# Double-buffering the PSUM target of the query transposes over bank pairs 6/7 and 0/1 in both attention preparation loops

A Trainium2 kernel in raw Bass, reviewed for correctness before it was run.

## The reference

~~~python
import numpy as np
import jax
import jax.numpy as jnp
def _softmax(x, axis=-1):
    return jax.nn.softmax(x, axis=axis)
def _gelu(x):
    return jax.nn.gelu(x, approximate=True)
def _silu(x):
    return jax.nn.silu(x)
def _sigmoid(x):
    return jax.nn.sigmoid(x)
def _layernorm(x, axis=-1, eps=1e-05):
    m = jnp.mean(x, axis=axis, keepdims=True)
    v = jnp.var(x, axis=axis, keepdims=True)
    return (x - m) / jnp.sqrt(v + eps)
def _scatter_add(tgt, idx, src, axis=0):
    return tgt.at[idx].add(src)
def _segment_sum(src, seg, n):
    return jax.ops.segment_sum(src, seg, n)
kernel_name = 'mk_decoder_preln_d1_seqx_r4_8e9115'
def setup_inputs(seed: int=0):
    np.random.seed(seed)
    _w = jnp.asarray
    def _rec_inputs():
        import jax
        import jax.numpy as jnp
        _rk = jax.random.key(seed)
        x = -0.0002928 + 1 * jax.random.normal(jax.random.fold_in(_rk, 1), (2, 1024, 256), jnp.float32)
        _lenS = 1024 - jax.random.randint(jax.random.fold_in(_rk, 7), (2,), 0, max(1, 1024 // 4) + 1, jnp.int32)
        _lenS2 = 77 - jax.random.randint(jax.random.fold_in(_rk, 8), (2,), 0, max(1, 77 // 4) + 1, jnp.int32)
        _ctx_1024P = jax.random.normal(jax.random.fold_in(_rk, 11), (2, 16, 256), jnp.float32)
        _ctx_1024c = jax.random.dirichlet(jax.random.fold_in(_rk, 511), 0.3 * jnp.ones((16,), jnp.float32), (2, 77))
        _ctx_1024t = jnp.einsum('bsk,bkd->bsd', _ctx_1024c, _ctx_1024P)
        _ctx_1024t = _ctx_1024t * jax.lax.rsqrt(jnp.mean(jnp.square(_ctx_1024t)) + 1e-12) * 0.953939
        ctx_1024 = -1.39393e-06 + 0.999914 * (_ctx_1024t + 0.3 * jax.random.normal(jax.random.fold_in(_rk, 611), (2, 77, 256), jnp.float32))
        return (x, ctx_1024)
    x, ctx_1024 = _rec_inputs()
    def _L0_attn_setup():
        import jax, jax.numpy as jnp
        import numpy as np
        N_EMBD = 256
        N_HEAD = 16
        HEAD_DIM = N_EMBD // N_HEAD
        LATENT_DIM = N_EMBD // 2
        B, T = (4, 512)
        key = jax.random.key(seed)
        ks = jax.random.split(key, 5)
        def init(k, fan_in, fan_out):
            bound = 1.0 / np.sqrt(fan_in)
            return jax.random.uniform(k, (fan_in, fan_out), jnp.float32, -bound, bound)
        return {'x': jax.random.normal(ks[0], (B, T, N_EMBD), jnp.float32), 'Wc_down': init(ks[1], N_EMBD, LATENT_DIM), 'Wq_up': init(ks[2], LATENT_DIM, N_EMBD), 'Wkv_up': init(ks[3], LATENT_DIM, 2 * HEAD_DIM), 'Wc_proj': init(ks[4], N_EMBD, N_EMBD)}
    _L0_attn_all = _L0_attn_setup()
    _L0_attn_in = {k: v for k, v in _L0_attn_all.items() if k in ('Wc_down', 'Wq_up', 'Wkv_up', 'Wc_proj')}
    del _L0_attn_all
    def _L0_xattn_setup():
        import jax, jax.numpy as jnp
        import numpy as np
        DIM = 256
        HEADS = 16
        HEAD_DIM = DIM // HEADS
        SCALE = HEAD_DIM ** (-0.5)
        B, N, S = (2, 512, 512)
        def _slice_head(x, W_qkv, b_qkv, idx):
            b, l, _ = x.shape
            qkv = (x @ W_qkv + b_qkv).reshape(b, l, 3, HEADS, HEAD_DIM)
            return jnp.transpose(qkv[:, :, idx], (0, 2, 1, 3))
        key = jax.random.key(seed)
        ks = jax.random.split(key, 5)
        return {'query': jax.random.normal(ks[0], (B, N, DIM), dtype=jnp.float32), 'key': jax.random.normal(ks[1], (B, S, DIM), dtype=jnp.float32), 'value': jax.random.normal(ks[2], (B, S, DIM), dtype=jnp.float32), 'W_qkv': jax.random.normal(ks[3], (DIM, 3 * DIM), dtype=jnp.float32) * DIM ** (-0.5), 'b_qkv': jnp.zeros((3 * DIM,), dtype=jnp.float32), 'W_out': jax.random.normal(ks[4], (DIM, DIM), dtype=jnp.float32) * DIM ** (-0.5), 'b_out': jnp.zeros((DIM,), dtype=jnp.float32)}
    _L0_xattn_all = _L0_xattn_setup()
    _L0_xattn_in = {k: v for k, v in _L0_xattn_all.items() if k in ('W_qkv', 'b_qkv', 'W_out', 'b_out')}
    del _L0_xattn_all
    def _L0_ffn_setup():
        import jax, jax.numpy as jnp
        import numpy as np
        B, S, D, E, F = (2, 256, 256, 14, 512)
        key = jax.random.key(seed)
        k0, k1, k2, k3 = jax.random.split(key, 4)
        h = jax.random.normal(k0, (B, S, D), jnp.float32)
        gate_w = jax.random.normal(k1, (E, D), jnp.float32) * 0.02
        w1 = jax.random.normal(k2, (E, D, F), jnp.float32) * (1.0 / np.sqrt(D).astype(np.float32))
        b1 = jnp.zeros((E, F), jnp.float32)
        w2 = jax.random.normal(k3, (E, F, D), jnp.float32) * (1.0 / np.sqrt(F).astype(np.float32))
        b2 = jnp.zeros((E, D), jnp.float32)
        return {'h': h, 'gate_w': gate_w, 'w1': w1, 'b1': b1, 'w2': w2, 'b2': b2}
    _L0_ffn_all = _L0_ffn_setup()
    _L0_ffn_in = {k: v for k, v in _L0_ffn_all.items() if k in ('gate_w', 'w1', 'b1', 'w2', 'b2')}
    del _L0_ffn_all
    return {'x': x, 'ctx_1024': ctx_1024, 'L0_attn_Wc_down': _L0_attn_in['Wc_down'], 'L0_attn_Wq_up': _L0_attn_in['Wq_up'], 'L0_attn_Wkv_up': _L0_attn_in['Wkv_up'], 'L0_attn_Wc_proj': _L0_attn_in['Wc_proj'], 'L0_xattn_W_qkv': _L0_xattn_in['W_qkv'], 'L0_xattn_b_qkv': _L0_xattn_in['b_qkv'], 'L0_xattn_W_out': _L0_xattn_in['W_out'], 'L0_xattn_b_out': _L0_xattn_in['b_out'], 'L0_ffn_gate_w': _L0_ffn_in['gate_w'], 'L0_ffn_w1': _L0_ffn_in['w1'], 'L0_ffn_b1': _L0_ffn_in['b1'], 'L0_ffn_w2': _L0_ffn_in['w2'], 'L0_ffn_b2': _L0_ffn_in['b2']}
def reference(x, ctx_1024, L0_attn_Wc_down, L0_attn_Wq_up, L0_attn_Wkv_up, L0_attn_Wc_proj, L0_xattn_W_qkv, L0_xattn_b_qkv, L0_xattn_W_out, L0_xattn_b_out, L0_ffn_gate_w, L0_ffn_w1, L0_ffn_b1, L0_ffn_w2, L0_ffn_b2):
    import jax
    import jax.numpy as jnp
    def _L0_attn_ref(x, Wc_down, Wq_up, Wkv_up, Wc_proj):
        import jax, jax.numpy as jnp
        import numpy as np
        N_EMBD = 256
        N_HEAD = 16
        HEAD_DIM = N_EMBD // N_HEAD
        LATENT_DIM = N_EMBD // 2
        B, T = (4, 512)
        Bsz, Tlen, C = x.shape
        latent = x @ Wc_down
        q = (latent @ Wq_up).reshape(Bsz, Tlen, N_HEAD, HEAD_DIM)
        kv = latent @ Wkv_up
        k, v = (kv[..., :HEAD_DIM], kv[..., HEAD_DIM:])
        scale = 1.0 / np.sqrt(HEAD_DIM)
        att = jnp.einsum('bthd,bsd->bhts', q, k) * scale
        causal = jnp.tril(jnp.ones((Tlen, Tlen), dtype=bool))
        att = jnp.where(causal[None, None], att, -jnp.inf)
        att = jax.nn.softmax(att, axis=-1)
        y = jnp.einsum('bhts,bsd->bthd', att, v).reshape(Bsz, Tlen, C)
        return y @ Wc_proj
    def _L0_xattn_ref(query, key, value, W_qkv, b_qkv, W_out, b_out):
        import jax, jax.numpy as jnp
        import numpy as np
        DIM = 256
        HEADS = 16
        HEAD_DIM = DIM // HEADS
        SCALE = HEAD_DIM ** (-0.5)
        B, N, S = (2, 512, 512)
        def _slice_head(x, W_qkv, b_qkv, idx):
            b, l, _ = x.shape
            qkv = (x @ W_qkv + b_qkv).reshape(b, l, 3, HEADS, HEAD_DIM)
            return jnp.transpose(qkv[:, :, idx], (0, 2, 1, 3))
        q = _slice_head(query, W_qkv, b_qkv, 0)
        k = _slice_head(key, W_qkv, b_qkv, 1)
        v = _slice_head(value, W_qkv, b_qkv, 2)
        attn = jnp.einsum('bhnd,bhsd->bhns', q, k) * SCALE
        attn = jax.nn.softmax(attn, axis=-1)
        out = jnp.einsum('bhns,bhsd->bhnd', attn, v)
        out = jnp.transpose(out, (0, 2, 1, 3)).reshape(query.shape[0], query.shape[1], DIM)
        return out @ W_out + b_out
    def _L0_ffn_ref(h, gate_w, w1, b1, w2, b2):
        import jax, jax.numpy as jnp
        import numpy as np
        B, S, D, E, F = (2, 256, 256, 14, 512)
        Bb, Ss, Dd = h.shape
        x = h.reshape(Bb * Ss, Dd)
        logits = x @ gate_w.T
        probs = jax.nn.softmax(logits, axis=-1)
        top2_p, top2_i = jax.lax.top_k(probs, 2)
        w = top2_p / jnp.maximum(top2_p.sum(-1, keepdims=True), 1e-10)
        hh = jnp.einsum('nd,edf->nef', x, w1) + b1
        hh = jax.nn.gelu(hh, approximate=False)
        all_out = jnp.einsum('nef,efd->ned', hh, w2) + b2
        n = jnp.arange(x.shape[0])
        out0 = all_out[n, top2_i[:, 0]]
        out1 = all_out[n, top2_i[:, 1]]
        moe_out = w[:, 0:1] * out0 + w[:, 1:2] * out1
        result = jnp.clip(x + moe_out, -100.0, 100.0).reshape(Bb, Ss, Dd)
        return result
    x = x + _L0_attn_ref(_layernorm(x, axis=-1), L0_attn_Wc_down, L0_attn_Wq_up, L0_attn_Wkv_up, L0_attn_Wc_proj)
    x = x + _L0_xattn_ref(_layernorm(x, axis=-1), ctx_1024, ctx_1024, L0_xattn_W_qkv, L0_xattn_b_qkv, L0_xattn_W_out, L0_xattn_b_out)
    x = x + _L0_ffn_ref(_layernorm(x, axis=-1), L0_ffn_gate_w, L0_ffn_w1, L0_ffn_b1, L0_ffn_w2, L0_ffn_b2)
    return x
_drawn_inputs = setup_inputs
def setup_inputs(seed=0):
    import zlib
    import numpy as np
    out = dict(_drawn_inputs(seed))
    spreads = {'L0_xattn_b_qkv': (0.0, 0.1),
     'L0_xattn_b_out': (0.0, 0.1),
     'L0_ffn_b1': (0.0, 0.355),
     'L0_ffn_b2': (0.0, 0.1)}
    factors = {'L0_attn_Wq_up': 6.48}
    for name, (base, spread) in spreads.items():
        noise = np.random.default_rng([zlib.crc32(name.encode()), seed]).standard_normal(out[name].shape)
        drawn = base * np.exp(spread * noise) if base else spread * noise
        out[name] = jnp.asarray(drawn.astype(out[name].dtype))
    for name, factor in factors.items():
        out[name] = (out[name] * factor).astype(out[name].dtype)
    return out
~~~

## The kernel before

This version passed the check below.

Parts that the change does not touch are left out, as marked.

~~~python
from contextlib import ExitStack
import concourse.bass as bass
from concourse import mybir
ALU = mybir.AluOpType
ACT = mybir.ActivationFunctionType
BF16 = mybir.dt.bfloat16
F16 = mybir.dt.float16
U32 = mybir.dt.uint32
I32 = mybir.dt.int32
F32 = mybir.dt.float32
AX_X = mybir.AxisListType.X
P = 128
EPS = 1e-5
CREDIT = 1
BIG = -1.0e30
UP = 64.0
SPLIT = 6
def decoder_layer(nc, x, ctx_in, w_down, w_qup, w_kvup, w_proj, w_qkv, b_qkv, w_out, b_out,
                  gate_w, w1, b1, w2, b2, out):
    B, T, D = x.shape
    S = ctx_in.shape[1]
    E, _, F = w1.shape
    HD = w_kvup.shape[1] // 2
    H = D // HD
    LAT = w_down.shape[1]
    C = D // P
    FC = F // P
    NT = T // P
    N = B * NT
    KQ = SPLIT * HD
    KM = KQ + 3
    HV = HD + 1
    HG = 4
    G = H // HG
    SCALE = float(HD) ** -0.5
    SP = 80
    NX = (2 * T * B + E * (P - 1)) // P
    NX += (NX + 1) % 2
    LEVELS = T * B // P
    WPE = C * F
    assert LAT == P and WPE == FC * D and KQ <= 96 and HG * P == 512 and S <= SP
    EARLY = 8
    ZERO = [(k, min(k + 2 * WPE // D, NX)) for k in range(0, NX, 2 * WPE // D)]
    with ExitStack() as stack:
        def sb(name, shape, dt=F32):
            return stack.enter_context(nc.sbuf_tensor(name, shape, dt))
        def sem(name):
            return stack.enter_context(nc.semaphore(name))
        ps = stack.enter_context(nc.psum_tensor("ps", [P, 8, 512], F32))
        def bank(k):
            return ps[:, k, :]
        X = sb("X", [P, N, D])
        WORDS = E * 2 * WPE
        BIGBUF = sb("BIGBUF", [P, WORDS])
# ... lines 55 to 70 left out
        QT = place([N, H, P], BF16)
        QF = place([NT, D + 2 * HD])
        QX = place([2, H, SPLIT, HD], BF16)
        qrest = place([H, HD])
        KX = place([NT, KQ + 16], BF16)
        KX2 = place([B, H, KQ + 16], BF16)[0:S]
        KV2 = place([B, 2 * D])[0:S]
        KT = place([B, T], BF16)
        LT = place([T])
# ... lines 80 to 84 left out
        XN = sb("XN", [P, NT, D])
        XT = sb("XT", [P, C, T])
        ARENA = sb("ARENA", [P, E * D])
        PR = ARENA[:, 0:3 * 2 * 512].rearrange("p (a u t) -> p a u t", a=3, u=2)
        YN = ARENA[:, 3 * 2 * 512:3 * 2 * 512 + 2 * D].rearrange("p (a d) -> p a d", a=2)
        b2all = ARENA[:].rearrange("p (e d) -> p e d", e=E)
        STG = [sb("STG", [P, 2 * WPE])[:], XN[:].rearrange("p n d -> p (n d)")]
        XN3 = sb("XN3", [P, N, D])
        taken[0] = 0
        CX = place([B, D], src=XN3)[0:S]
        CT = place([B, C, S], src=XN3)
# ... lines 96 to 99 left out
        VX = place([N, 32], src=XN3)
# ... lines 101 to 118 left out
        KTBUF = sb("KTBUF", [P, 1, B * H * SP // 2])
# ... lines 120 to 124 left out
        MP = sb("MP", [P, 2, 3, H], BF16)
        MT = sb("MT", [3 * H, 2, P], BF16)
        rinv = sb("rinv", [P, 2, H])
        YF = XT[:, 0, :].rearrange("p (a t) -> p a t", a=2)
        YT = sb("YT", [P, 2, C, P])
# ... lines 130 to 164 left out
        TE = sb("TE", [1, NX], I32)
        teh = sb("teh", [1, NX])
        TE3 = sb("TE3", [1, NX], I32)
        XG = XN[:, 0:2, :]
        X16 = XN[:, 2:4, :].rearrange("p a d -> p (a d)").bitcast(F16).rearrange("p (a h c t) -> p a h c t", a=2, h=2, c=C)
        YS = XN[:, 4:6, :]
        HF = XT[:, 0, :].rearrange("p (a f) -> p a f", a=2)
        H16 = XT[:, 1, :].bitcast(F16).rearrange("p (a h f) -> p a h f", a=2, h=2)
        RET = BIGBUF[:, 0:2 * N * D].rearrange("p (k n d) -> p k n d", k=2, n=N)
        FINAL = BIGBUF[:, 2 * N * D:3 * N * D].rearrange("p (n d) -> p n d", n=N)
        XS = nc.dram_tensor("sorted_in", (NX * P, D), F32, kind="Internal").ap()
        YD = nc.dram_tensor("sorted_out", (NX * P, D), F32, kind="Internal").ap()
        names = """w_loaded ctx_loaded consts zeros_set var_ready rstd_ready xn_ready xn_transposed
            xt_ready lat_done lat_ready qkv_done qf_ready qh_ready qm_ready qx_ready qx_transposed qt_ready kx_ready kx_transposed kt_ready
            cx_transposed ct_ready kv2_done kv2_ready kx2_ready kx2_transposed kt2_ready""".split()
        s = {k: sem(k) for k in names}
# ... lines 181 to 192 left out
        smallT, smallT_ready = sem("small_transposed"), sem("smallT_ready")
        v = {k: sem("x_" + k) for k in """var_ready rstd_ready xn_ready xn_transposed xt_ready q_done qf_ready qh_ready qm_ready qx_ready
            qx_transposed qt_ready smax_full smax_free mp_ready mt_full mt_ready st_full p_ready pv_done yf_ready yf_turned
            yn_ready yn_transposed yt_ready proj_done x2_ready""".split()}
        vrows = [sem("x_mrows_even"), sem("x_mrows_odd")]
        rt = {k: sem("r_" + k) for k in """var_ready rstd_ready xn_ready xn_transposed xt_ready lg_done lg_ready ex_ready
            hot_ready""".split()}
        zeros_ready, zeroed, b2_loaded = sem("zeros_ready"), sem("zeroed_loaded"), sem("b2_loaded")
# ... lines 201 to 213 left out
        LEAD = 2
# ... lines 215 to 226 left out
        def schedule():
            order = []
            for n in range(min(LEAD, N)):
                order += [("max", n, k) for k in range(len(max_tiles(items[n][1])))] + [("mt", n, 0)]
            flat = [(n, p) for n in range(N) for p in range(len(pairs(items[n][1])))]
            order += [("st",) + flat[0]]
            for q, (n, p) in enumerate(flat):
                np_ = len(pairs(items[n][1]))
                maxima = []
                if n + LEAD < N:
                    m = [("max", n + LEAD, k) for k in range(len(max_tiles(items[n + LEAD][1])))]
                    maxima = m[len(m) * p // np_:len(m) * (p + 1) // np_]
                if n > 0 and p == 0:
# ... lines 240 to 256 left out
        order = schedule()
        ring = [o for o in order if o[0] in ("max", "mt")]
        ring_at = {o: k for k, o in enumerate(ring)}
        def maxima_to(r):
            return sum(o[0] == "max" for o in ring[:r + 1])
        def chunks(i):
            return 2 if (i + 1) * P > 512 else 1
# ... lines 264 to 269 left out
        def _(sp):
# ... lines 271 to 276 left out
            for n in range(N):
                sp.wait_ge(mt_ready, n + 1)
                b, i = items[n]
                for k in range(3):
                    sp.dma_start(QT[KQ + k:KQ + k + 1, b * NT + i, :, :],
                                 MT[k * H:(k + 1) * H, n % 2, :]).then_inc(mrows[n % 2], 16)
            sp.wait_ge(zeroed, 16 * len(ZERO))
# ... lines 284 to 289 left out
            with sp.Fori(0, B) as b:
                for i in range(NT):
                    sp.wait_ge(v["mt_ready"], CREDIT + b * NT + (i + 1))
                    for k in range(3):
                        sp.dma_start(QT[KQ + k:KQ + k + 1, bass.ds(b * NT + i, 1), :, :].rearrange("p n h t -> p (n h) t"),
                                     MT[k * H:(k + 1) * H, i % 2, :]).then_inc(vrows[i % 2], 16)
            for first_expert, done, turns in ((EARLY + 2, 2, (E - EARLY - 2) // 2), (0, E - EARLY, EARLY // 2)):
                with sp.Fori(0, turns) as u:
                    for a in range(2):
                        sp.wait_ge(w["hi_ready"], CREDIT + u * 2 + max(done + a - 1, 0))
                        sp.wait_ge(w["lo_ready"], CREDIT + u * 2 + max(done + a - 1, 0))
                        expert = bass.ds(u * 2 + (first_expert + a), 1)
                        sp.dma_start(STG[a][:, 0:WPE].rearrange("p (c f) -> p c f", c=C),
# ... lines 303 to 332 left out
        def _(pool):
# ... lines 334 to 402 left out
            for n in range(N):
                if chunks(items[n][1]) == 1:
                    pool.wait_ge(smax_free, maxima_to(ring_at[("max", n, len(max_tiles(items[n][1])) - 1)]))
                else:
                    pool.wait_ge(nm_ready, sum(chunks(i) == 2 for _, i in items[:n + 1]))
# ... lines 408 to 432 left out
            with pool.Fori(0, B) as b:
                step = stepper(b, chain[0], 2 * NT)
                for i in range(NT):
                    pool.wait_ge(v["smax_free"], CREDIT + b * NT + (i + 1))
                    pool.wait_ge(v["mt_ready"], CREDIT + b * NT + max(i - 1, 0))
                    m = nm[:, i % 2, :]
                    pool.wait_ge(v["mp_ready"], CREDIT + b * NT + i)
# ... lines 440 to 444 left out
            chain[0] += B * 2 * NT
            pool.wait_ge(v["qt_ready"], CREDIT + N)
            for k in range(E - EARLY):
                pool.wait_ge(stg_loaded[k % 2], 32 * (k // 2 + 1))
# ... lines 449 to 468 left out
        def _(act):
            def apart(a):
                nc.scalar.copy(scratch_act[:, a:a + 1], ones_act[:])
            def first_parts(b, i, sems):
                act.wait_ge(sems["qx_transposed"], CREDIT + b * NT + max(i - 1, 0))
                nc.scalar.copy(QX[:, i % 2, :, 0:3, :],
                               bank(3 + i % 2)[:, 0:D].rearrange("p (h d) -> p h d", h=H).unsqueeze(2)
# ... lines 476 to 495 left out
            with act.Fori(0, B) as b:
                for i in range(NT):
                    act.wait_ge(s["xn_transposed"], CREDIT + b * NT + (i + 1))
                    act.wait_ge(s["lat_done"], CREDIT + b * 2)
                    nc.scalar.copy(XT[:, :, i * P:(i + 1) * P],
                                   bank(i % 2)[:, 0:C * P].rearrange("p (c t) -> p c t", c=C)).then_inc(s["xt_ready"], 1)
                    if i % 4 == 3:
                        g = i // 4
# ... lines 504 to 515 left out
            for kind, n, k in order:
# ... lines 517 to 522 left out
                elif kind == "st":
                    q = pair_at[(n, k)]
                    act.wait_ge(st_full, q + 1)
                    if q >= 3:
                        act.wait_ge(pv_done, q - 2)
                    nc.scalar.activation(PR[:, q % 3, :, :], ps[:, 2 * (q % 2):2 * (q % 2) + 2, :], ACT.Exp,
                                         scale=SCALE).then_inc(p_ready, 1)
                elif kind == "yf":
# ... lines 531 to 540 left out
            for b in range(B):
                act.wait_ge(s["kx2_transposed"], CREDIT + b + 1)
                nc.scalar.copy(KT2[0:KM, b, :, 0:S].rearrange("p (a h) s -> p a h s", a=2),
                               ps[:, 4 + 2 * b:6 + 2 * b, :].bitcast(BF16)[0:KM, :, 0:8 * SP].rearrange("p a (h s) -> p a h s", s=SP)[:, :, :, 0:S]
                               ).then_inc(s["kt2_ready"], 1)
            with act.Fori(0, B) as b:
                for i in range(NT):
                    act.wait_ge(v["xn_transposed"], CREDIT + b * NT + (i + 1))
                    act.wait_ge(v["q_done"], CREDIT + b * NT)
                    nc.scalar.copy(XT[:, :, i * P:(i + 1) * P],
                                   bank(i % 2)[:, 0:C * P].rearrange("p (c t) -> p c t", c=C)).then_inc(v["xt_ready"], 1)
                for i in range(NT):
                    act.wait_ge(v["q_done"], CREDIT + b * NT + (i + 1))
# ... lines 554 to 561 left out
            for i in range(N + 3):
                if i < N:
                    for q in (2 * i, 2 * i + 1):
# ... lines 565 to 567 left out
                        k = 4 + 2 * (q % 2)
                        nc.scalar.activation(PR[0:S, q % 3, :, :], ps[0:S, k:k + 2, :], ACT.Exp,
                                             scale=SCALE).then_inc(v["p_ready"], 1)
                if 1 <= i <= N:
# ... lines 572 to 583 left out
            for t in range(N):
# ... lines 585 to 587 left out
                nc.scalar.copy(XT[:, :, (t % NT) * P:(t % NT + 1) * P],
                               bank(t % 2)[:, 0:C * P].rearrange("p (c t) -> p c t", c=C)).then_inc(rt["xt_ready"], 1)
            act.wait_ge(rt["lg_ready"], CREDIT + 1)
            nc.scalar.activation(ex[:], lg[:], ACT.Exp).then_inc(rt["ex_ready"], 1)
# ... lines 592 to 629 left out
        def _(dve):
# ... lines 631 to 646 left out
            LINKS = 5
            with dve.Fori(0, B) as b:
# ... lines 649 to 654 left out
                    ins = nc.vector.bn_stats(stats[:, i, :], X[:, bass.ds(b * NT + i, 1), :])
                step(ins)
                apart()
                for i in range(NT):
                    ins = nc.vector.bn_aggr(mv[:, i, :], stats[:, i, :])
                step(ins)
                nc.vector.tensor_scalar(ve[:, :], mv[:, :, 1], EPS, None, ALU.add).then_inc(s["var_ready"], 1)
                dve.wait_ge(s["rstd_ready"], CREDIT + b + 1)
                for i in range(NT):
                    dve.wait_ge(s["xn_transposed"], CREDIT + b * NT)
                    nc.vector.tensor_scalar(XN[:, i:i + 1, :], X[:, bass.ds(b * NT + i, 1), :], mv[:, i, 0:1], rstd[:, i:i + 1],
                                            ALU.subtract, ALU.mult).then_inc(s["xn_ready"], 1)
                middle_parts(b, 0, s)
                for i in range(NT):
                    if i + 1 < NT:
                        middle_parts(b, i + 1, s)
                    if i == NT - 2:
                        dve.wait_ge(s["qf_ready"], CREDIT + b * NT + NT)
                        dve.wait_ge(s["kx_transposed"], CREDIT + b)
                        k = QF[:, :, D:D + HD]
                        part = [KX[:, :, r * HD:(r + 1) * HD] for r in range(SPLIT)]
                        for r in (3, 5):
                            nc.vector.tensor_copy(part[r], k)
                        step(nc.vector.tensor_copy(part[0], k))
                        step(nc.vector.tensor_tensor(krest[:], k, part[0], ALU.subtract))
                        nc.vector.tensor_copy(part[4], krest[:])
                        step(nc.vector.tensor_copy(part[1], krest[:]))
                        nc.vector.tensor_copy(VX[:, bass.ds(b * NT, NT), 0:HD], QF[:, :, D + HD:D + 2 * HD])
                        nc.vector.tensor_tensor(part[2], krest[:], part[1], ALU.subtract).then_inc(s["kx_ready"], 1)
                    dve.wait_ge(s["qx_transposed"], CREDIT + b * NT + (i + 1))
                    nc.vector.tensor_copy(QT[0:KQ, bass.ds(b * NT + i, 1), :, :],
                                          ps[:, 6:8, :].bitcast(BF16)[0:KQ].rearrange("p a (h t) -> p (a h) t", t=P)
                                          ).then_inc(s["qt_ready"], 1)
                assert local[0] == LINKS
                dve.wait_ge(x_loaded[1], 16)
                dve.wait_ge(s["kx_transposed"], CREDIT + b + 1)
                nc.vector.tensor_copy(KT[0:KM, bass.ds(b, 1), :], bank(5).bitcast(BF16)[0:KM, :]).then_inc(s["kt_ready"], 1)
            chain[0] = B * LINKS
            for kind, n, k in order:
                b, i = items[n]
                if kind == "max":
                    h0, nh, s0, ns, c = max_tiles(i)[k]
                    r = ring_at[(kind, n, k)]
                    dve.wait_ge(smax_full, r + 1)
                    if k == 0 and n >= 2:
                        dve.wait_ge(mp_ready, n - 1)
                    two = chunks(i) == 2
                    last = k == len(max_tiles(i)) - 1
                    dst = nmx[:, n % 2, c, h0:h0 + nh] if two else nm[:, n % 2, h0:h0 + nh]
                    ins = nc.vector.tensor_reduce(dst, bank(4 + r % 2)[:, 0:nh * ns].rearrange("p (h s) -> p h s", h=nh),
                                                  AX_X, ALU.max, negate=True)
                    ins.then_inc(smax_free, 1)
                    if last and two:
                        dve.wait_ge(smax_free, maxima_to(r))
                        nc.vector.tensor_tensor(nm[:, n % 2, :], nmx[:, n % 2, 0, :], nmx[:, n % 2, 1, :],
                                                ALU.min).then_inc(nm_ready, 1)
                elif kind == "ytr":
                    y = bank(6 + n % 2).rearrange("p (a g v) -> p a g v", a=HG, g=G)
                    dve.wait_ge(yf_turned, n + 1)
                    if n >= 2:
                        dve.wait_ge(yn_transposed, n - 1)
                    ri = rinv[:, n % 2, :].rearrange("p (a g) -> p a g", a=HG)
                    link(nc.vector.reciprocal(ri, y[:, :, :, HD]))
# ... lines 718 to 725 left out
                local = [0]
                def step(ins):
                    local[0] += 1
                    assert local[0] <= per
                    ins.then_inc(dve_chain, 1)
                    dve.wait_ge(dve_chain, b * per + (base + local[0]))
                return step
            def norm(b, step, sems, before, to):
                if True:
                    for i in range(NT):
                        ins = nc.vector.bn_stats(stats[:, i, :], X[:, bass.ds(b * NT + i, 1), :])
                    step(ins)
                    apart()
                    for i in range(NT):
                        ins = nc.vector.bn_aggr(mv[:, i, :], stats[:, i, :])
                    step(ins)
                    nc.vector.tensor_scalar(ve[:, :], mv[:, :, 1], EPS, None, ALU.add).then_inc(sems["var_ready"], 1)
                    dve.wait_ge(sems["rstd_ready"], CREDIT + b + 1)
                    dve.wait_ge(before[0], CREDIT + before[1])
                    for i in range(NT):
                        nc.vector.tensor_scalar(to(b, i), X[:, bass.ds(b * NT + i, 1), :], mv[:, i, 0:1],
                                                rstd[:, i:i + 1], ALU.subtract, ALU.mult).then_inc(sems["xn_ready"], 1)
            dve.wait_ge(x1_ready, N)
            with dve.Fori(0, B) as b:
                norm(b, stepper(b, chain[0], 2), v, (v["xn_transposed"], b * NT), lambda b, i: XN[:, i:i + 1, :])
                middle_parts(b, 0, v)
                for i in range(NT):
                    if i + 1 < NT:
                        middle_parts(b, i + 1, v)
                    dve.wait_ge(v["qx_transposed"], CREDIT + b * NT + (i + 1))
                    nc.vector.tensor_copy(QT[0:KQ, bass.ds(b * NT + i, 1), :, :],
                                          ps[:, 6:8, :].bitcast(BF16)[0:KQ].rearrange("p a (h t) -> p (a h) t", t=P)
                                          ).then_inc(v["qt_ready"], 1)
            chain[0] += B * 2
            with dve.Fori(0, B) as b:
                for i in range(NT):
                    dve.wait_ge(v["smax_full"], CREDIT + b * NT + (i + 1))
                    dve.wait_ge(v["mp_ready"], CREDIT + b * NT + max(i - 1, 0))
                    nc.vector.tensor_reduce(nm[:, i % 2, 0:12].rearrange("p (a h) -> p a h", a=2),
                                            ps[:, 3 * (i % 2):3 * (i % 2) + 2, 0:6 * S].rearrange("p a (h s) -> p a h s", s=S),
                                            AX_X, ALU.max, negate=True)
                    nc.vector.tensor_reduce(nm[:, i % 2, 12:16], bank(3 * (i % 2) + 2)[:, 0:4 * S].rearrange("p (h s) -> p h s", s=S),
                                            AX_X, ALU.max, negate=True).then_inc(v["smax_free"], 1)
            def variances(b):
                for t in range(b * NT, (b + 1) * NT):
                    ins = nc.vector.bn_aggr(mv3[:, t, :], stats3[:, t, :])
                link(ins)
                row = slice(b * NT, (b + 1) * NT)
                nc.vector.tensor_scalar(ve3[:, row], mv3[:, row, 1], EPS, None, ALU.add).then_inc(rt["var_ready"], 1)
            for i in range(N + 4):
                if i < N:
                    nc.vector.tensor_tensor(X[:, i, :], X[:, i, :], bout[:], ALU.add)
                if 2 <= i <= N + 1:
                    t = i - 2
                    y = bank(t % 4).rearrange("p (a g v) -> p a g v", a=HG, g=G)
                    dve.wait_ge(v["yf_turned"], CREDIT + t + 1)
                    if t >= 2:
                        dve.wait_ge(v["yn_transposed"], CREDIT + t - 1)
                    ri = rinv[:, t % 2, :].rearrange("p (a g) -> p a g", a=HG)
                    link(nc.vector.reciprocal(ri, y[:, :, :, HD]))
                    nc.vector.tensor_tensor(YN[:, t % 2, :].rearrange("p (a g d) -> p a g d", g=G, a=HG), y[:, :, :, 0:HD],
                                            ri.unsqueeze(3).to_broadcast([P, HG, G, HD]), ALU.mult).then_inc(v["yn_ready"], 1)
                if i % 2 == 0 and 4 <= i < 4 + 2 * (E - EARLY):
# ... lines 789 to 816 left out
            dve.wait_ge(rt["lg_done"], CREDIT + N)
            link(nc.vector.tensor_reduce(lmax[:], l3, AX_X, ALU.max))
            nc.vector.tensor_tensor(lg[:], l3, wide(lmax[:]), ALU.subtract).then_inc(rt["lg_ready"], 1)
            dve.wait_ge(rt["ex_ready"], CREDIT + 1)
# ... lines 821 to 823 left out
            for t in range(N):
                ins = nc.vector.max(top[:, t, :], pr[:, t, :])
            link(ins)
            for t in range(N):
# ... lines 828 to 830 left out
            link(nc.vector.tensor_tensor(wsum[:], top[:, :, 0], top[:, :, 1], ALU.add))
            link(nc.vector.tensor_scalar(wsum[:], wsum[:], 1e-10, None, ALU.max))
            link(nc.vector.reciprocal(lsum[:], wsum[:]))
            nc.vector.tensor_tensor(wts[:], top[:, :, 0:2], lsum[:].unsqueeze(2).to_broadcast([P, N, 2]), ALU.mult)
# ... lines 835 to 905 left out
            give(0, NX - 1)
            for g in range(4):
                dve.wait_ge(returned[g], 16 * 2 * (N // 4))
                group = slice(g * (N // 4), (g + 1) * (N // 4))
                for k, into in ((0, XN3), (1, FINAL)):
                    for n in range(N)[group]:
                        ins = nc.vector.scalar_tensor_tensor(out=FINAL[:, n, :], in0=RET[:, k, n, :], scalar=wts[:, n, k:k + 1],
                                                             in1=into[:, n, :], op0=ALU.mult, op1=ALU.add)
                    link(ins)
                link(nc.vector.tensor_scalar(FINAL[:, group, :], FINAL[:, group, :], 100.0, -100.0, ALU.min, ALU.max))
                nc.vector.tensor_tensor(FINAL[:, group, :], FINAL[:, group, :], X[:, group, :], ALU.add).then_inc(fin_ready, 1)
        @block.tensor
        def _(pe):
            mm, tr = nc.tensor.matmul, nc.tensor.transpose
            pe.wait_ge(s["consts"], 1)
            pe.wait_ge(s["ctx_loaded"], 32)
            pe.wait_ge(s_small, 96)
            for b in range(B):
                for c in range(C):
                    tr(bank(0)[:, (b * C + c) * S:(b * C + c + 1) * S], CX[:, b, c * P:(c + 1) * P], ident[0:S, 0:S])
            for c in range(C):
                ins = tr(bank(1)[:, c * E:(c + 1) * E], gaterow[:, c * P:(c + 1) * P], ident[0:E, 0:E])
            for c in range(FC):
                ins = tr(bank(1)[:, (C + c) * E:(C + c + 1) * E], b1row[:, c * P:(c + 1) * P], ident[0:E, 0:E])
            ins.then_inc(s["cx_transposed"], 1)
            pe.wait_ge(s["w_loaded"], 64)
            pe.wait_ge(s["ct_ready"], CREDIT + 3)
            with pe.Fori(0, B) as b:
                for i in range(NT):
                    pe.wait_ge(s["xn_ready"], CREDIT + b * NT + (i + 1))
                    pe.wait_ge(s["xt_ready"], CREDIT + b * NT + max(i - 1, 0))
                    for c in range(C):
                        ins = tr(bank(i % 2)[:, c * P:(c + 1) * P], XN[:, i, c * P:(c + 1) * P], ident[:])
                    ins.then_inc(s["xn_transposed"], 1)
                    if i % 4 == 3:
                        g = i // 4
                        pe.wait_ge(s["xt_ready"], CREDIT + b * NT + (i + 1))
                        pe.wait_ge(s["lat_ready"], CREDIT + b * 2 + g)
                        for c in range(C):
                            ins = mm(bank(2), wdown[:, c, :], XT[:, c, g * 512:(g + 1) * 512], start=c == 0, stop=c == C - 1)
                        ins.then_inc(s["lat_done"], 1)
                for i in range(NT + 1):
                    if i < NT:
                        pe.wait_ge(s["lat_ready"], CREDIT + b * 2 + (i // 4 + 1))
                        pe.wait_ge(s["qh_ready"], CREDIT + b * NT + max(i - 1, 0))
                        mm(bank(3 + i % 2)[:, 0:D + 2 * HD], LT[:, i * P:(i + 1) * P], wqkvup[:], start=True,
                           stop=True).then_inc(s["qkv_done"], 1)
                    if i >= 1:
                        t = i - 1
                        pe.wait_ge(s["qx_ready"], CREDIT + b * NT + (t + 1))
                        pe.wait_ge(s["qt_ready"], CREDIT + b * NT + t)
                        for h in range(H):
                            ins = tr(bank(6 + h // 8).bitcast(BF16)[0:KQ, (h % 8) * P:(h % 8 + 1) * P],
                                     QX[:, t % 2, h, :, :].rearrange("p r d -> p (r d)"), identb[:])
                        ins.then_inc(s["qx_transposed"], 1)
                pe.wait_ge(s["kx_ready"], CREDIT + b + 1)
                pe.wait_ge(s["kt_ready"], CREDIT + b)
                for i in range(NT):
                    ins = tr(bank(5).bitcast(BF16)[0:KM, i * P:(i + 1) * P], KX[:, i, 0:KM], identb[:])
                ins.then_inc(s["kx_transposed"], 1)
            for b in range(B):
                mm(bank(b)[0:S, :], ones1[0:1, 0:S], bqkv[0:1, D:3 * D], start=True, stop=False)
                for c in range(C):
                    ins = mm(bank(b)[0:S, :], CT[:, b, c, :], wqkv[:, c, D:3 * D], start=False, stop=c == C - 1)
                ins.then_inc(s["kv2_done"], 1)
            pe.wait_ge(s["kv2_ready"], CREDIT + B)
            pe.wait_ge(s["qt_ready"], CREDIT + N)
            pe.wait_ge(s["kt_ready"], CREDIT + B)
            pe.wait_ge(s["qh_ready"], CREDIT + N)
            for kind, n, k in order:
                b, i = items[n]
                t = b * NT + i
                r = ring_at.get((kind, n, k))
                if r is not None and r >= 2:
                    prev = ring[r - 2]
                    if prev[0] == "max":
                        pe.wait_ge(smax_free, maxima_to(r - 2))
                    else:
                        pe.wait_ge(mt_ready, prev[1] + 1)
                if kind == "max":
                    h0, nh, s0, ns, c = max_tiles(i)[k]
                    diag = s0 + ns == (i + 1) * P
                    for a in range(nh):
                        ins = mm(bank(4 + r % 2)[:, a * ns:(a + 1) * ns], QT[0:KQ, t, h0 + a, :], KT[0:KQ, b, s0:s0 + ns],
                                 start=a == 0, stop=not diag and a == nh - 1, skip_group_check=True)
                        if diag:
# ... lines 992 to 994 left out
                elif kind == "mt":
                    pe.wait_ge(mp_ready, n + 1)
                    tr(bank(4 + r % 2).bitcast(BF16)[0:3 * H, 0:P], MP[:, n % 2, :, :].rearrange("p k h -> p (k h)"),
                       identb[:]).then_inc(smax_full, 1)
                elif kind == "st":
# ... lines 1000 to 1016 left out
                    for u, (g, j) in enumerate(pairs(i)[k]):
                        ins = mm(bank(6 + n % 2)[32 * g:32 * g + 32, :], VX[:, b * NT + j, :], PR[:, q % 3, u, :],
                                 start=j == 0, stop=j == i)
                    ins.then_inc(pv_done, 1)
                elif kind == "ytr":
                    pe.wait_ge(yf_ready, n + 1)
                    for a in range(HG):
                        ins = tr(bank(6 + n % 2)[:, a * P:(a + 1) * P], YF[:, n % 2, a * P:(a + 1) * P], ident[:])
                    ins.then_inc(yf_turned, 1)
                elif kind == "yt":
                    pe.wait_ge(yn_ready, n + 1)
                    for c in range(C):
                        ins = tr(bank(6 + n % 2)[:, c * P:(c + 1) * P], YN[:, n % 2, c * P:(c + 1) * P], ident[:])
                    ins.then_inc(yn_transposed, 1)
                elif kind == "proj":
                    pe.wait_ge(yt_ready, n + 1)
                    for c in range(C):
                        ins = mm(bank(6 + n % 2)[:, D:2 * D], YT[:, n % 2, c, :], wproj[:, c, :], start=c == 0, stop=c == C - 1)
                    ins.then_inc(proj_done, 1)
            pe.wait_ge(x1_ready, N)
            pe.wait_ge(p_ready, len(pair_at))
            for b in range(B):
                pe.wait_ge(s["kx2_ready"], CREDIT + b + 1)
                for h in range(H):
                    ins = tr(bank(4 + 2 * b + h // 8).bitcast(BF16)[0:KM, (h % 8) * SP:(h % 8) * SP + S],
                             KX2[:, b, h, 0:KM], identb[0:S, 0:S])
                ins.then_inc(s["kx2_transposed"], 1)
            with pe.Fori(0, B) as b:
                for i in range(NT):
                    pe.wait_ge(v["xn_ready"], CREDIT + b * NT + (i + 1))
                    pe.wait_ge(v["xt_ready"], CREDIT + b * NT + max(i - 1, 0))
                    for c in range(C):
                        ins = tr(bank(i % 2)[:, c * P:(c + 1) * P], XN[:, i, c * P:(c + 1) * P], ident[:])
                    ins.then_inc(v["xn_transposed"], 1)
                for i in range(NT + 1):
                    if i < NT:
                        pe.wait_ge(v["xt_ready"], CREDIT + b * NT + (i + 1))
                        pe.wait_ge(v["qh_ready"], CREDIT + b * NT + max(i - 1, 0))
                        mm(bank(3 + i % 2)[:, 0:D], ones1[0:1, :], bqkv[0:1, 0:D], start=True, stop=False)
                        for c in range(C):
                            ins = mm(bank(3 + i % 2)[:, 0:D], XT[:, c, i * P:(i + 1) * P], wqkv[:, c, 0:D], start=False,
                                     stop=c == C - 1)
                        ins.then_inc(v["q_done"], 1)
                    if i >= 1:
                        t = i - 1
                        pe.wait_ge(v["qx_ready"], CREDIT + b * NT + (t + 1))
                        pe.wait_ge(v["qt_ready"], CREDIT + b * NT + t)
                        for h in range(H):
                            ins = tr(bank(6 + h // 8).bitcast(BF16)[0:KQ, (h % 8) * P:(h % 8 + 1) * P],
                                     QX[:, t % 2, h, :, :].rearrange("p r d -> p (r d)"), identb[:])
                        ins.then_inc(v["qx_transposed"], 1)
            pe.wait_ge(v["xt_ready"], CREDIT + N)
            pe.wait_ge(v["qh_ready"], CREDIT + N)
            with pe.Fori(0, B) as b:
                for i in range(NT + 2):
                    if i < NT:
                        pe.wait_ge(v["qt_ready"], CREDIT + b * NT + (i + 1))
                        pe.wait_ge(v["smax_free"], CREDIT + b * NT + max(i - 1, 0))
                        for h in range(H):
                            ins = mm(bank(3 * (i % 2) + h // 6)[:, (h % 6) * S:(h % 6 + 1) * S],
                                     QT[0:KQ, bass.ds(b * NT + i, 1), h, :].rearrange("p n t -> p (n t)"),
                                     KT2[0:KQ, bass.ds(b, 1), h, 0:S].rearrange("p n t -> p (n t)"), start=h % 6 == 0,
                                     stop=h % 6 == 5 or h == H - 1, skip_group_check=True)
                        ins.then_inc(v["smax_full"], 1)
                    if i >= 2:
                        t = i - 2
                        pe.wait_ge(v["mp_ready"], CREDIT + b * NT + (t + 1))
                        pe.wait_ge(v["mt_ready"], CREDIT + b * NT + max(t - 1, 0))
                        mm(bank(6 + t % 2)[0:3 * H, 0:P], MP[:, t % 2, :, :].rearrange("p k h -> p (k h)"),
                           identb[:], start=True, stop=True).then_inc(v["mt_full"], 1)
            pe.wait_ge(v["mt_ready"], CREDIT + N)
            pe.wait_ge(v["smax_free"], CREDIT + N)
            for i in range(N + 4):
                if i < N:
                    b = i // NT
                    pe.wait_ge(vrows[i % 2], CREDIT + 48 * (i // 2 + 1))
                    for q in (2 * i, 2 * i + 1):
                        if q >= 2:
                            pe.wait_ge(v["p_ready"], CREDIT + q - 1)
                        for a in range(8):
# ... lines 1097 to 1114 left out
                if 2 <= i <= N + 1:
                    t = i - 2
                    pe.wait_ge(v["yf_ready"], CREDIT + t + 1)
                    for a in range(HG):
                        ins = tr(bank(t % 4)[:, a * P:(a + 1) * P], YF[:, t % 2, a * P:(a + 1) * P], ident[:])
                    ins.then_inc(v["yf_turned"], 1)
                if 3 <= i <= N + 2:
                    t = i - 3
                    pe.wait_ge(v["yn_ready"], CREDIT + t + 1)
                    for c in range(C):
                        ins = tr(bank(t % 4)[:, c * P:(c + 1) * P], YN[:, t % 2, c * P:(c + 1) * P], ident[:])
                    ins.then_inc(v["yn_transposed"], 1)
                if i >= 4:
# ... lines 1128 to 1133 left out
            for i in range(N + 1):
                if i < N:
                    pe.wait_ge(rt["xn_ready"], CREDIT + i + 1)
                    if i >= 2:
                        pe.wait_ge(rt["xt_ready"], CREDIT + i - 1)
                    for c in range(C):
                        ins = tr(bank(i % 2)[:, c * P:(c + 1) * P], XN3[:, i, c * P:(c + 1) * P], ident[:])
                    ins.then_inc(rt["xn_transposed"], 1)
                if i >= 1:
                    t = i - 1
                    pe.wait_ge(rt["xt_ready"], CREDIT + t + 1)
                    for c in range(C):
                        ins = mm(bank(2)[:, t * E:(t + 1) * E], XT[:, c, (t % NT) * P:(t % NT + 1) * P], gateT[:, c, :],
# ... lines 1147 to 1157 left out
            def turn(u, c):
# ... lines 1159 to 1161 left out
                for k in range(C):
                    ins = tr(bank(c % 2)[:, k * P:(k + 1) * P], XG[:, c % 2, k * P:(k + 1) * P], ident[:])
                ins.then_inc(e["xg_transposed"], 1)
            PARTS = ((0, 0), (0, 1), (1, 0))
# ... lines 1166 to 1208 left out
_INS = ['x', 'ctx_1024', 'L0_attn_Wc_down', 'L0_attn_Wq_up', 'L0_attn_Wkv_up', 'L0_attn_Wc_proj', 'L0_xattn_W_qkv',
        'L0_xattn_b_qkv', 'L0_xattn_W_out', 'L0_xattn_b_out', 'L0_ffn_gate_w', 'L0_ffn_w1', 'L0_ffn_b1', 'L0_ffn_w2',
        'L0_ffn_b2']
_OUTS = [((2, 1024, 256), 'float32')]
def kernel(**inputs):
# ... lines 1214 to 1219 left out
    for name in _INS:
        a = _np.ascontiguousarray(inputs[name])
        arrays[f"in_{name}_dram"] = a
        args.append(nc.dram_tensor(f"in_{name}_dram", a.shape, _mybir.dt.from_np(a.dtype), kind="ExternalInput").ap())
    for i, (shape, dtype) in enumerate(_OUTS):
        dt = _mybir.dt.from_np(_np.dtype(dtype))
        args.append(nc.dram_tensor(f"out_{i}_dram", shape, dt, kind="ExternalOutput").ap())
# ... lines 1227 to 1231 left out
~~~

## The change

The 16 per-head query transposes of each token tile used to land in PSUM banks 6 and 7 only, so PE had to wait for VectorE to empty them into `QT` before turning the next tile. The change alternates tiles between banks 6/7 (even) and banks 0/1 (odd), which are idle once the `XN` transposes of that trip have been copied to `XT`. The `qt_ready` wait is relaxed by one tile so PE can turn tile t while VectorE still copies tile t-1. New waits on `xt_ready` and `qt_ready` guard the hand-over of banks 0/1 between their two uses, in the self-attention and the cross-attention preparation.

~~~diff
--- before.py
+++ after.py
@@ -682,9 +682,9 @@
                         nc.vector.tensor_copy(VX[:, bass.ds(b * NT, NT), 0:HD], QF[:, :, D + HD:D + 2 * HD])
                         nc.vector.tensor_tensor(part[2], krest[:], part[1], ALU.subtract).then_inc(s["kx_ready"], 1)
                     dve.wait_ge(s["qx_transposed"], CREDIT + b * NT + (i + 1))
                     nc.vector.tensor_copy(QT[0:KQ, bass.ds(b * NT + i, 1), :, :],
-                                          ps[:, 6:8, :].bitcast(BF16)[0:KQ].rearrange("p a (h t) -> p (a h) t", t=P)
+                                          ps[:, (6, 0)[i % 2]:(8, 2)[i % 2], :].bitcast(BF16)[0:KQ].rearrange("p a (h t) -> p (a h) t", t=P)
                                           ).then_inc(s["qt_ready"], 1)
                 assert local[0] == LINKS
                 dve.wait_ge(x_loaded[1], 16)
                 dve.wait_ge(s["kx_transposed"], CREDIT + b + 1)
@@ -753,9 +753,9 @@
                     if i + 1 < NT:
                         middle_parts(b, i + 1, v)
                     dve.wait_ge(v["qx_transposed"], CREDIT + b * NT + (i + 1))
                     nc.vector.tensor_copy(QT[0:KQ, bass.ds(b * NT + i, 1), :, :],
-                                          ps[:, 6:8, :].bitcast(BF16)[0:KQ].rearrange("p a (h t) -> p (a h) t", t=P)
+                                          ps[:, (6, 0)[i % 2]:(8, 2)[i % 2], :].bitcast(BF16)[0:KQ].rearrange("p a (h t) -> p (a h) t", t=P)
                                           ).then_inc(v["qt_ready"], 1)
             chain[0] += B * 2
             with dve.Fori(0, B) as b:
                 for i in range(NT):
@@ -933,8 +933,10 @@
             with pe.Fori(0, B) as b:
                 for i in range(NT):
                     pe.wait_ge(s["xn_ready"], CREDIT + b * NT + (i + 1))
                     pe.wait_ge(s["xt_ready"], CREDIT + b * NT + max(i - 1, 0))
+                    if i == 0:
+                        pe.wait_ge(s["qt_ready"], CREDIT + b * NT)
                     for c in range(C):
                         ins = tr(bank(i % 2)[:, c * P:(c + 1) * P], XN[:, i, c * P:(c + 1) * P], ident[:])
                     ins.then_inc(s["xn_transposed"], 1)
                     if i % 4 == 3:
@@ -952,11 +954,13 @@
                            stop=True).then_inc(s["qkv_done"], 1)
                     if i >= 1:
                         t = i - 1
                         pe.wait_ge(s["qx_ready"], CREDIT + b * NT + (t + 1))
-                        pe.wait_ge(s["qt_ready"], CREDIT + b * NT + t)
+                        pe.wait_ge(s["qt_ready"], CREDIT + b * NT + max(t - 1, 0))
+                        if t == 1:
+                            pe.wait_ge(s["xt_ready"], CREDIT + b * NT + NT)
                         for h in range(H):
-                            ins = tr(bank(6 + h // 8).bitcast(BF16)[0:KQ, (h % 8) * P:(h % 8 + 1) * P],
+                            ins = tr(bank((6, 0)[t % 2] + h // 8).bitcast(BF16)[0:KQ, (h % 8) * P:(h % 8 + 1) * P],
                                      QX[:, t % 2, h, :, :].rearrange("p r d -> p (r d)"), identb[:])
                         ins.then_inc(s["qx_transposed"], 1)
                 pe.wait_ge(s["kx_ready"], CREDIT + b + 1)
                 pe.wait_ge(s["kt_ready"], CREDIT + b)
@@ -1044,8 +1048,10 @@
             with pe.Fori(0, B) as b:
                 for i in range(NT):
                     pe.wait_ge(v["xn_ready"], CREDIT + b * NT + (i + 1))
                     pe.wait_ge(v["xt_ready"], CREDIT + b * NT + max(i - 1, 0))
+                    if i == 0:
+                        pe.wait_ge(v["qt_ready"], CREDIT + b * NT)
                     for c in range(C):
                         ins = tr(bank(i % 2)[:, c * P:(c + 1) * P], XN[:, i, c * P:(c + 1) * P], ident[:])
                     ins.then_inc(v["xn_transposed"], 1)
                 for i in range(NT + 1):
@@ -1059,11 +1065,13 @@
                         ins.then_inc(v["q_done"], 1)
                     if i >= 1:
                         t = i - 1
                         pe.wait_ge(v["qx_ready"], CREDIT + b * NT + (t + 1))
-                        pe.wait_ge(v["qt_ready"], CREDIT + b * NT + t)
+                        pe.wait_ge(v["qt_ready"], CREDIT + b * NT + max(t - 1, 0))
+                        if t == 1:
+                            pe.wait_ge(v["xt_ready"], CREDIT + b * NT + NT)
                         for h in range(H):
-                            ins = tr(bank(6 + h // 8).bitcast(BF16)[0:KQ, (h % 8) * P:(h % 8 + 1) * P],
+                            ins = tr(bank((6, 0)[t % 2] + h // 8).bitcast(BF16)[0:KQ, (h % 8) * P:(h % 8 + 1) * P],
                                      QX[:, t % 2, h, :, :].rearrange("p r d -> p (r d)"), identb[:])
                         ins.then_inc(v["qx_transposed"], 1)
             pe.wait_ge(v["xt_ready"], CREDIT + N)
             pe.wait_ge(v["qh_ready"], CREDIT + N)
~~~

## The check

The check is the build for the chip, then a run in the instruction-level simulator with its race detector on. The run must end, and the outputs must be finite and agree with the reference within bounds. The ways it can end:

A. it passes
B. a data race: two accesses to the same memory (SBUF, PSUM or DRAM) that nothing orders, a PSUM bank conflict among them
C. a semaphore race: a wait that different increments can meet, or an increment or clear that is not ordered with a wait and can change what the wait sees
D. deadlock or hang: instructions wait on each other for ever, whether the build finds the cycle, the simulator stops, or the run times out
E. NaN or inf turns up in an output or on the way
F. wrong values: finite, but they differ from the reference by more than the check allows
G. a read of memory that was never written or still holds another tile's data, or an access out of bounds
H. the build refuses the kernel: no space, an operand or instruction that the hardware rules do not allow, or a check of the builder such as low-precision accumulation
I. the chip stops the program with an error

## The review, before the run

The risk lies in banks 0 and 1. They gain a writer (PE, odd t) and a reader (VectorE, `ps[:, 0:2, :]`). Every other user of these banks must now be ordered against that reader.

**Inside the loops.**
- Indices agree: PE writes `bank((6, 0)[t % 2] + h // 8)` and VectorE reads `6:8` or `0:2` by the same parity. Shape, bf16 view and partitions 0:96 are unchanged.
- Reuse of a pair: tile t overwrites tile t-2, so `qt_ready` must reach `b*NT + t-1`. The wait `max(t - 1, 0)` gives this for t ≥ 1. For t = 0 it asks for the whole previous trip.
- `XN` transposes then odd tiles: at t = 1 PE waits for `xt_ready` at `b*NT + NT`, so ACT has emptied banks 0/1.
- Odd tiles then the next trip's `XN` transposes: at i = 0 PE waits for `qt_ready` at `b*NT`, so all eight copies of the previous trip are done.
- `QX` slots are still guarded by `qx_transposed`. That semaphore follows the PE read, so the looser `qt_ready` wait does not affect it.

**Semaphores.** `qt_ready` has one visible incrementing engine, rising by one per tile, 16 in all plus the credit. The new waits ask for at most values that are reached, and none closes a cycle.

**After the self-attention loop.** The last tile, b = 1, t = 7, is odd, so its transposes sit in banks 0/1.
- After signalling `qx_transposed`, PE waits for `kx_ready` at `CREDIT + 2`. VectorE gives this at i = 6, before its copies of tiles 6 and 7.
- PE also waits for `kt_ready` at `CREDIT + 1`, which comes from the previous trip.
- PE then issues eight transposes into bank 5 and falls into `mm(bank(b)[0:S, :], ones1[0:1, 0:S], ..., start=True, ...)`, which writes banks 0 and 1.
- `pe.wait_ge(s["qt_ready"], CREDIT + N)` stands only after these matmuls. No earlier wait covers VectorE's copy of tile 7.
- That copy reads 2048 bf16 elements per partition, about 1 to 2 µs. The eight transposes take well under that, so the two probably overlap in time as well.
- Before the change tile 7 was in banks 6/7 and the missing wait was harmless.

**After the cross-attention loop.** The same gap is wider here.
- PE waits for `v["xt_ready"]` and `v["qh_ready"]` at `CREDIT + N`. Both concern work before the last transposes.
- The maxima loop begins with `pe.wait_ge(v["qt_ready"], CREDIT + b * NT + (i + 1))`. At b = 0, i = 0 this is 2 of a final 17, long since met. `smax_free` at `CREDIT + 0` is met by the credit.
- PE then writes `bank(3 * (i % 2) + h // 6)`, so banks 0, 1 and 2, straight after signalling tile 15. VectorE is only beginning `tensor_copy` from `ps[:, 0:2]`.
- Partitions overlap fully: the write covers 0:128 and the read 0:96. Nothing orders the pair.
- The old layout was safe because banks 6/7 were next written by the `mt` matmul. That one waits for `mp_ready`, which follows VectorE's maxima and so its earlier copies.

The Trainium skill's PSUM page says the chip neither arbitrates nor stalls a PE write against a VectorE read in one bank and quadrant. It raises a collision and the read may return wrong data. Corrupted `QT` for the last tile could also give wrong values, but the race detector should report the unordered pair first.

**Other points.** Numerics and dtypes are unchanged. No memory is newly read before being written, no new allocation is made, and no operand form is new to the builder.

Least trust: the exits of the two PE loops, where banks 0/1 pass to the key/value matmuls and to the maxima matmuls with no wait for the last `QT` copy. A `qt_ready` wait at `CREDIT + N` before each would close them.

Chances: A 4%, B 90%, C 1%, D 1%, E 0.5%, F 2.5%, G 0.5%, H 0.3%, I 0.2%.
Forecast: B.

## The result

The version failed with a data race.

~~~text
PsumBankConflict: PSUM bank conflict (core 0): DVE READ(ps) and the earlier PE WRITE(ps) both use PSUM bank 0, partitions 0-31, and nothing orders them: the earlier instruction is PE instruction #339 and engine DVE is only synchronized with PE instructions through #330. Two engines may not access one 2048-byte PSUM bank within the same 32-partition quadrant at the same time, reads included and whether or not their bytes overlap (here partitions 0-76 on PE and 0-95 on DVE): the bank is one single-ported RAM per partition and the hardware does not arbitrate. On trn2 the NEFF runs to completion and NRT reports TRAINIUM_NC_ERROR_TYPE_PSUM_COLLISION (NRT_EXEC_COMPLETED_WITH_ERR, code 1004), a colliding read can return corrupted data and a colliding Activation or DVE write is mostly dropped; measured for every pairing of a PE write, an Activation read or write and a DVE read or write in one block, clean across quadrants and across banks. Order the two with a semaphore wait, or put them on different banks. (neuron-cc's scheduler fences such pairs, in a pass concourse does not run; Tile serializes the accesses to each PSUM bank.)
Prior Instruction I-4767 :  PE Matmult out=[dt.float32@ps_set:[[4096, 77], [1, 512]]] in=[dt.float32@bqkv_set+256:[[768, 1], [1, 512]], dt.float32@ones1_set:[[128, 1], [1, 77]]] start_tensor_calc=True stop_tensor_calc=False tile_size=(32, 128) tile_position=(0, 0) 
Current Instruction I-2931 : DVE TensorCopy out=[dt.bfloat16@BIGBUF_set:R[DVE_tmp_2936][[57344, 96], [1, 2048]]] in=[dt.bfloat16@ps_set:[[8192, 96], [1, 2048]]]  update:S[qt_ready]++1
~~~

## The repair

A later version passed the same check. Against the failing version:

~~~diff
--- before.py
+++ after.py
@@ -961,25 +961,25 @@
                         for h in range(H):
                             ins = tr(bank((6, 0)[t % 2] + h // 8).bitcast(BF16)[0:KQ, (h % 8) * P:(h % 8 + 1) * P],
                                      QX[:, t % 2, h, :, :].rearrange("p r d -> p (r d)"), identb[:])
                         ins.then_inc(s["qx_transposed"], 1)
                 pe.wait_ge(s["kx_ready"], CREDIT + b + 1)
                 pe.wait_ge(s["kt_ready"], CREDIT + b)
                 for i in range(NT):
                     ins = tr(bank(5).bitcast(BF16)[0:KM, i * P:(i + 1) * P], KX[:, i, 0:KM], identb[:])
                 ins.then_inc(s["kx_transposed"], 1)
+            pe.wait_ge(s["qt_ready"], CREDIT + N)
             for b in range(B):
                 mm(bank(b)[0:S, :], ones1[0:1, 0:S], bqkv[0:1, D:3 * D], start=True, stop=False)
                 for c in range(C):
                     ins = mm(bank(b)[0:S, :], CT[:, b, c, :], wqkv[:, c, D:3 * D], start=False, stop=c == C - 1)
                 ins.then_inc(s["kv2_done"], 1)
             pe.wait_ge(s["kv2_ready"], CREDIT + B)
-            pe.wait_ge(s["qt_ready"], CREDIT + N)
             pe.wait_ge(s["kt_ready"], CREDIT + B)
             pe.wait_ge(s["qh_ready"], CREDIT + N)
             for kind, n, k in order:
                 b, i = items[n]
                 t = b * NT + i
                 r = ring_at.get((kind, n, k))
                 if r is not None and r >= 2:
                     prev = ring[r - 2]
                     if prev[0] == "max":
@@ -1067,18 +1067,19 @@
                         t = i - 1
                         pe.wait_ge(v["qx_ready"], CREDIT + b * NT + (t + 1))
                         pe.wait_ge(v["qt_ready"], CREDIT + b * NT + max(t - 1, 0))
                         if t == 1:
                             pe.wait_ge(v["xt_ready"], CREDIT + b * NT + NT)
                         for h in range(H):
                             ins = tr(bank((6, 0)[t % 2] + h // 8).bitcast(BF16)[0:KQ, (h % 8) * P:(h % 8 + 1) * P],
                                      QX[:, t % 2, h, :, :].rearrange("p r d -> p (r d)"), identb[:])
                         ins.then_inc(v["qx_transposed"], 1)
+            pe.wait_ge(v["qt_ready"], CREDIT + N)
             pe.wait_ge(v["xt_ready"], CREDIT + N)
             pe.wait_ge(v["qh_ready"], CREDIT + N)
             with pe.Fori(0, B) as b:
                 for i in range(NT + 2):
                     if i < NT:
                         pe.wait_ge(v["qt_ready"], CREDIT + b * NT + (i + 1))
                         pe.wait_ge(v["smax_free"], CREDIT + b * NT + max(i - 1, 0))
                         for h in range(H):
                             ins = mm(bank(3 * (i % 2) + h // 6)[:, (h % 6) * S:(h % 6 + 1) * S],
~~~

## Which parts matter

Each of these was run through the same check:

- only the part of the repair at lines 970 to 970 (from `for b in range(B):`) of the failing version: failed with a data race, as before
- only the part of the repair at lines 976 to 976 (from `pe.wait_ge(s["qt_ready"], CREDIT + N)`) of the failing version: failed with a data race, as before
- only the part of the repair at lines 1076 to 1076 (from `pe.wait_ge(v["xt_ready"], CREDIT + N)`) of the failing version: failed with a data race, as before
- the repair without its part at lines 970 to 970 (from `for b in range(B):`) of the failing version: failed with a data race, as before
- the repair without its part at lines 976 to 976 (from `pe.wait_ge(s["qt_ready"], CREDIT + N)`) of the failing version: passed the check
- the repair without its part at lines 1076 to 1076 (from `pe.wait_ge(v["xt_ready"], CREDIT + N)`) of the failing version: failed with a data race, as before

## Why

The fault lies at the exits of the two PE loops, not inside them. Odd query tiles now land in banks 0 and 1, but the code after each loop still reuses those banks as if VectorE were not reading them.

**First exit.** The reported write has 77 partitions, 512 columns, and inputs `ones1` and `bqkv_set+256`. That is `mm(bank(b)[0:S, :], ones1[0:1, 0:S], bqkv[0:1, D:3 * D], start=True, stop=False)` with b = 0. The reported read is the 96-partition, 2048-element copy that updates `qt_ready`. It touches bank 0, so it is the copy of an odd tile.

The instruction numbers place it, if each `tr` and `mm` call counts as one PE instruction:
- Before the loop there are 4 + 2 + 4 = 10 transposes.
- Each trip issues 16 `XN` transposes, 4 latent matmuls, 8 projections, 128 query transposes and 8 `KX` transposes, which is 164.
- Two trips bring the count to 338, so #339 is the first key/value matmul.
- #330 is the last query transpose of the second trip, eight before the end.

VectorE is synchronized through #330 because its copy of that trip's tile 7 waits for `qx_transposed`. Nothing connects that copy with #339 in either direction. After tile 7, PE waits for `kx_ready`, which VectorE gives at i = 6. It also waits for `kt_ready` at `CREDIT + b`, which the previous trip supplies. PE then transposes `KX` into bank 5 and reaches the key/value matmuls. `pe.wait_ge(s["qt_ready"], CREDIT + N)` comes only after them. The tool lists the PE write as the earlier of the two, so in that run the matmul was already recorded when the copy was checked.

**Second exit.** After the cross-attention loop PE waits for `v["xt_ready"]` and `v["qh_ready"]`. Its maxima loop then begins with a `qt_ready` target of `CREDIT + 1`, long since met, and writes `bank(3 * (i % 2) + h // 6)`, which is banks 0, 1 and 2 for i = 0. The copy of the last odd tile may still be reading banks 0 and 1.

In the version before, the query transposes used banks 6 and 7 only, so neither exit touched a bank that VectorE was still copying into `QT`.

**What removes it.** Two added lines do:
- `pe.wait_ge(s["qt_ready"], CREDIT + N)` before the key/value matmuls;
- `pe.wait_ge(v["qt_ready"], CREDIT + N)` after the cross-attention loop.

With N = 16 each asks for 17, which is reached only when all sixteen copies have completed, since the increment is on the copy itself. The waits therefore put the read before the write and cure the race rather than silence the check. They add no cycle: the last tile's copy itself waits for `qx_transposed`, which PE signals before either wait, and the version with both waits ran to its end.

The part runs decide which lines count. Each wait alone fails, and the repair without either one fails, both with a data race. Deleting the old `qt_ready` wait lower down has no part in the cure: the repair without that deletion passes, and the deletion alone fails. The old wait is simply redundant once the earlier one exists.

**Not settled.** The message text of the part runs is not shown, so the second pair is read from the code and from the failure without its wait. The waits the change placed inside the loops stay in the passing version, but no run tested whether each is needed.

## On a chip

Yes, it could do harm: the Trainium skill's PSUM page says that a PE write and a VectorE read in the same bank and quadrant at the same time raise a collision error, and that the read mostly returns wrong data. From the code, if the matmuls land wholly before the copy, `QT` would instead hold key/value or score bits in a large part of that tile (the key/value write covers partitions 0-76 of the 96 read). Whether the accesses overlap on a chip was not run.

## The review in hindsight

The review was right in letter and in place. The deciding step was to follow PE past the end of the loop with the last tile in hand: "b = 1, t = 7, is odd, so its transposes sit in banks 0/1", and then to ask which waits stand before the next writer of those banks. It found `kx_ready` given too early at i = 6 and the `qt_ready` wait placed after the matmuls.

It also named the second exit, and there it evaluated the existing `qt_ready` target as 2 of a final 17 instead of taking its presence as protection. Its proposed fix, a wait at `CREDIT + N` before each consumer, is the one the repair used: the part runs show that neither wait can be left out of it and that the two together pass the check.

The remark that the two "probably overlap in time as well" rests on estimated durations that no run shown measured. The conclusion did not need it, since the missing order is enough for the report.

## What to carry to other kernels

When a buffer is moved to other PSUM banks, list every later user of those banks, including the code after the loop, and find the wait that orders each against the last read of the new tenant. A handover guarded between trips does not cover the exit from the last trip. Put a number on each existing wait: one on the right semaphore may ask for a count that was met long ago, or may stand after the write it should guard. If the same rewrite is made in two loops, check both exits; here each needed its own wait.
